# A change to a kernel

A Trainium2 kernel in raw Bass. Each change is traced through the code before it is run; then its result is given, and at the end why.

## The inputs

From the reference program:

~~~python
kernel_name = 'mk_cond_resid_d4_seqx_r8_183e9a'
~~~

The reference program's inputs, by name, type and shape:

~~~text
x: float32 [8, 128, 512]
itok_Bx16_0_63: int32 [8, 16]
itok_B_207_1644: int32 [8]
itok_B_0_4: int32 [8]
itok_B_0_7: int32 [8]
itok_B_2_6: int32 [8]
L0_cond_Wq: float32 [4096, 512]
L0_cond_Wk: float32 [1024, 512]
L0_cond_Wv: float32 [1024, 512]
L0_cond_Wo: float32 [512, 4096]
L0_cond_q_norm_w: float32 [128]
L0_cond_k_norm_w: float32 [128]
L0_cond_k_cache: float32 [64, 32, 8, 128]
L0_cond_v_cache: float32 [64, 32, 8, 128]
L1_cond_weight: float32 [512, 512]
L1_cond_lora_A: float32 [5, 512, 32]
L1_cond_lora_B_w: float32 [512, 32]
L2_cond_W: float32 [512, 512]
L2_cond_Wr: float32 [8, 512]
L2_cond_A: float32 [8, 16, 512]
L2_cond_B: float32 [8, 512, 16]
L3_cond_W_gate: float32 [1376, 512]
L3_cond_W_up: float32 [1376, 512]
L3_cond_W_down: float32 [512, 1376]
L3_cond_A_gate: float32 [1, 16, 16, 512]
L3_cond_B_gate: float32 [1, 16, 1376, 16]
L3_cond_A_up: float32 [1, 16, 16, 512]
L3_cond_B_up: float32 [1, 16, 1376, 16]
L3_cond_A_down: float32 [1, 16, 16, 1376]
L3_cond_B_down: float32 [1, 16, 512, 16]
~~~

## The kernel

This version passes the check below. Parts that the changes do not touch are left out, as marked.

~~~python
from contextlib import ExitStack
import numpy as np
import concourse.bass as bass
from concourse import mybir
F32 = mybir.dt.float32
F32R = mybir.dt.float32r
I32 = mybir.dt.int32
ALU = mybir.AluOpType
ACT = mybir.ActivationFunctionType
P = 128
B, S, HID = 8, 128, 512
D, HQ, HK = 128, 32, 8
REP = HQ // HK
PAGES, PSIZE, NPP = 64, 32, 16
CACHE = NPP * PSIZE
KEYS = CACHE + S
KC = KEYS // P
HALF = KEYS // 2
DC = HID // P
NT = HK * B
GW = (REP * DC + 2 * DC + REP * DC) * P
PIECES = 8
PW = GW // PIECES
WKV = REP * DC * P
WWO = WKV + 2 * DC * P
QKV_PIECES = -(-WWO // PW)
POS_END = 1645
EPS = 1e-6
NEG = -1e30
# ... lines 30 to 33 left out
ER = E * R2
F, R3 = 1376, 16
BR = B * R3
LORA3_SCALE = 0.5
FT = -(-F // P)
FP = FT * P
HB = B // 2
HT = HB * S
FW = (DC + 1) * P * 2 + HID + P
GU, DN = slice(0, 1280), slice(1280, 1920)
F_GATE, F_GATE_B, F_UP, F_UP_B, F_DOWN, F_DOWN_A = 0, 512, 640, 1152, 1280, 1792
def ds(i, n=1):
    return bass.ds(i, n)
def build(nc, t, out):
    ctx = ExitStack()
    with ctx:
        def sb(name, shape, dt=F32, where=ctx):
            return where.enter_context(nc.sbuf_tensor(name, shape, dt))
        def sem(name):
            return ctx.enter_context(nc.semaphore(name))
# ... lines 54 to 56 left out
        banks = ctx.enter_context(nc.psum_tensor("banks", [P, 8, 512], F32))
# ... lines 58 to 76 left out
        qt_pair = sb("qt_pair", [P, 2, REP, P], F32R, where=att)
# ... lines 78 to 160 left out
        x_hi, x_lo = sem("x_hi"), sem("x_lo")
        w_hi, w_lo = sem("w_hi"), sem("w_lo")
# ... lines 163 to 167 left out
        q_done = sem("q_done")
# ... lines 169 to 174 left out
        qt_done = sem("qt_done")
        qt_hi, qt_lo = sem("qt_hi"), sem("qt_lo")
        kvp_done = sem("kvp_done")
        kv_copied = sem("kv_copied")
# ... lines 179 to 194 left out
        o_hi, o_lo = sem("o_hi"), sem("o_lo")
# ... lines 196 to 215 left out
        GSTEPS = 11
# ... lines 217 to 230 left out
        block = ctx.enter_context(nc.Block())
        def product(e, dst, lhs, rhs, first, last):
            e.matmul(dst, lhs(0), rhs(0), start=first, stop=False)
            e.matmul(dst, lhs(0), rhs(1), start=False, stop=False)
            return e.matmul(dst, lhs(1), rhs(0), start=False, stop=last)
        def steps(e, step):
            step(0, 0)
            with e.Fori(0, (NT - PIECES - 2) // 2) as i:
                step(2 * i + 1, 1)
                step(2 * i + 2, 0)
            step(NT - PIECES - 1, 1)
            with e.Fori(0, (PIECES - 2) // 2) as i:
                step(2 * i + NT - PIECES, 0, w=False)
                step(2 * i + NT - PIECES + 1, 1, w=False)
            step(NT - 2, 0, x=False, w=False)
            step(NT - 1, 1, x=False, w=False, nxt=False)
        def tiles(e, half, step):
            odd = (half * FT) % 2
            step(1, 1 - odd)
            step(2, odd)
            with e.Fori(0, (FT - 3) // 2) as i:
                step(2 * i + 3, 1 - odd)
                step(2 * i + 4, odd)
        def settle(e, k):
            e.tensor_tensor(spare[:, k:k + 1], ident[:, 0:1], ident[:, 0:1], ALU.mult)
        @block.sync
        def _(sp):
            def load_x(n, par):
                sp.dma_start(x_raw[:, par, :], t["xT"][ds(n % B), :, :].rearrange("a p n -> p (a n)")).then_inc(s_xin[par], 16)
            def load_w(m, par):
                sp.dma_start(w_raw[:, par, :], t["w_att"][ds(m), :, :].rearrange("a p n -> p (a n)")).then_inc(s_win[par], 16)
            def load_kv(n, par, used=False):
                g, b = n // B, n % B
                _, pages = nc.values_load_multi_w_load_instructions(
                    t["pages"][ds(b), :], engines=[sp.engine], min_val=0, max_val=PAGES - 1,
                    skip_runtime_bounds_check_because="page numbers are below PAGES")
                if used:
                    sp.wait_ge(v_lo, n - 1)
                    sp.wait_ge(kt_done, n - 1)
                for j, page in enumerate(pages):
                    a = PSIZE * (j % 4)
                    sp.dma_start(kv_raw[a:a + PSIZE, par, j // 4, :],
                                 t["kv"][ds(g), ds(page), :, :].rearrange("g a s n -> s (g a n)")).then_inc(s_kvin[par], 16)
# ... lines 274 to 282 left out
            for m in range(2, 4):
                sp.wait_ge(w_lo, m - 1)
                load_w(m, m % 2)
            for b in range(B):
                sp.dma_start(trig[:, b, :], t["trig"][ds(lengths[b], S), :]).then_inc(s_trig, 16)
            sp.dma_start(wnorm, t["wnorm"].partition_broadcast(P)).then_inc(s_trig, 16)
            for m in range(4, PIECES):
                sp.wait_ge(w_lo, m - 1)
                load_w(m, m % 2)
                if m == 5:
                    load_kv(0, 0)
                    load_x(1, 1)
                if m == 6:
                    load_kv(1, 1)
            sp.wait_ge(x_lo, 1)
            load_x(2, 0)
            sp.wait_ge(w_lo, PIECES - 1)
            load_w(PIECES, 0)
            sp.dma_start(acc[:], t["x"].rearrange("b s n -> s b n")).then_inc(s_acc0, 16)
            def step(n, par, x=True, w=True):
                if w:
                    sp.wait_ge(w_lo, n + PIECES)
                    load_w(n + 1 + PIECES, 1 - par)
                if x:
                    sp.wait_ge(x_lo, n + 2)
                    load_x(n + 3, 1 - par)
                load_kv(n + 2, par, True)
# ... lines 310 to 314 left out
            for n in range(last_w, NT - 2):
                step(n, n % 2, x=n + 3 < NT, w=False)
                if n == NT - PIECES + 1:
                    _, labels = nc.values_load_multi_w_load_instructions(
                        t["label"].unsqueeze(0), engines=[sp.engine], min_val=0, max_val=4,
                        skip_runtime_bounds_check_because="indices of block 1's LoRA are below 5")
                    sp.wait_ge(added, NT - PIECES)
                    sp.dma_start(w1_raw[:], t["w12"][0]).then_inc(s_w1, 16)
                    for b in range(B):
# ... lines 324 to 326 left out
            _, loras = nc.values_load_multi_w_load_instructions(
                t["lora"].unsqueeze(0), engines=[sp.engine], min_val=0, max_val=15,
                skip_runtime_bounds_check_because="indices of the feed-forward's LoRA are below 16")
            sp.wait_ge(added, NT)
            sp.dma_start(b1_raw[0:R1], t["b1"]).then_inc(s_b1, 16)
            sp.dma_start(ra_raw[:].rearrange("p c n -> p (c n)"), t["ra"]).then_inc(s_small, 16)
# ... lines 333 to 345 left out
            def load_fw(m, ft, par):
                raw = fw_raw[par]
                def load(lo, hi, src, done):
                    sp.dma_start(raw[:, lo:hi], t["fw"][src, ds(ft), :, :].rearrange("a p n -> p (a n)")).then_inc(done, 16)
# ... lines 350 to 354 left out
                sp.dma_start(raw[:, F_UP_B:F_UP_B + P], gu_b[:, 1, ds(ft * P, P)]).then_inc(s_gu[par], 16)
                if not (isinstance(m, int) and m < 2):
                    sp.wait_ge(dn_lo, m - 1)
                load(F_DOWN, F_DOWN_A, 2, s_dn[par])
# ... lines 359 to 371 left out
        def _(pool):
            def x_low(n, par):
                pool.wait_ge(x_hi, n + 1)
                pool.tensor_tensor(x_pair[par][:, 1], x_raw[:, par, :].rearrange("p (c n) -> p c n", c=DC),
                                   x_pair[par][:, 0].bitcast(F32), ALU.subtract).then_inc(x_lo, 1)
            def w_low(m, par):
                at = (m % (2 * PIECES)) * PW
                pool.wait_ge(w_hi, m + 1)
                pool.tensor_tensor(w_pair[:, 1, ds(at, PW)], w_raw[:, par, :],
                                   w_pair[:, 0, ds(at, PW)].bitcast(F32), ALU.subtract).then_inc(w_lo, 1)
            def v_low(n, par):
                pool.wait_ge(v_hi, n + 1)
                pool.tensor_tensor(v_pair[par][:, 1], kv_raw[:, par, :, D:2 * D],
                                   v_pair[par][:, 0].bitcast(F32), ALU.subtract).then_inc(v_lo, 1)
            def q_norm(n, par):
                pool.wait_ge(q_sq, n + 1)
                settle(pool, 0)
                pool.tensor_scalar(q_se[:], q_ss[:], D * EPS, None, ALU.add).then_inc(q_eps, 1)
                pool.wait_ge(q_eps, n + 1)
                pool.tensor_tensor(q_rs[par][:], q_se[:], half_neg[:], ALU.pow).then_inc(q_rsd, 1)
            def k_norm(n):
                pool.wait_ge(k_sq, n + 1)
                settle(pool, 1)
                pool.tensor_scalar(k_se[:], k_ss[:], D * EPS, None, ALU.add).then_inc(k_eps, 1)
                pool.wait_ge(k_eps, n + 1)
                pool.tensor_tensor(k_rs[:], k_se[:], half_neg[:, 0:1], ALU.pow).then_inc(k_rsd, 1)
            def q_rotate(n):
                pool.wait_ge(q_copied, n + 1)
                if isinstance(n, int) and n == 0:
                    pool.wait_ge(tab_done, 1)
                else:
                    pool.wait_ge(q_rot, n)
                pool.tensor_tensor(q_sin[:], q_sb[:], tabs[:, ds(n % B), 1, :].broadcast_to([P, REP, D]),
                                   ALU.mult).then_inc(q_msin, 1)
                pool.wait_ge(q_mcos, n + 1)
                pool.wait_ge(q_msin, n + 1)
                h = D // 2
                pool.tensor_tensor(q_cos[:, :, 0:h], q_cos[:, :, 0:h], q_sin[:, :, h:D], ALU.add)
                pool.tensor_tensor(q_cos[:, :, h:D], q_cos[:, :, h:D], q_sin[:, :, 0:h], ALU.add).then_inc(q_rot, 1)
            pool.memset(mask[:, :, CACHE:KEYS], 0.0)
            pool.memset(half_neg[:], -0.5).then_inc(halves, 1)
            x_low(0, 0)
            for m in range(QKV_PIECES + 1):
                w_low(m, m % 2)
            pool.wait_ge(halves, 1)
            q_rotate(0)
            k_norm(0)
            q_norm(0, 0)
            x_low(1, 1)
            w_low(PIECES - 2, 0)
            def step(n, par, x=True, w=True, nxt=True):
                v_low(n, par)
                if isinstance(n, int) and n == 0:
                    w_low(PIECES - 1, 1)
                if nxt:
                    q_rotate(n + 1)
                    k_norm(n + 1)
                    q_norm(n + 1, 1 - par)
                if x:
                    x_low(n + 2, par)
                if w:
                    w_low(n + PIECES, par)
            steps(pool, step)
            pool.wait_ge(added, NT - PIECES)
            pool.memset(a1_pair[:].rearrange("p k c n -> p (k c n)").bitcast(F32), 0.0).then_inc(a1_zero, 1)
            def a1_low(b):
                pool.wait_ge(a1_hi, b + 1)
                pool.tensor_tensor(a1_pair[:, 1, :, 0:R1], a1_raw[:, ds(b), :, :].rearrange("p b c r -> p (b c) r"),
                                   a1_pair[:, 0, :, 0:R1].bitcast(F32), ALU.subtract).then_inc(a1_lo, 1)
            a1_low(0)
            with pool.Fori(1, B) as b:
                a1_low(b)
            def fw_low(m, par, cols, hi_sem, lo_sem):
                pool.wait_ge(hi_sem, m + 1)
                pool.tensor_tensor(fw_pair[par][:, 1, cols], fw_raw[par][:, cols], fw_pair[par][:, 0, cols].bitcast(F32),
                                   ALU.subtract).then_inc(lo_sem, 1)
            def ff_step(m, par):
                fw_low(m, par, GU, gu_hi, gu_lo)
                fw_low(m - 1, 1 - par, DN, dn_hi, dn_lo)
# ... lines 451 to 457 left out
        def _(act):
            def copy_q(n):
                act.wait_ge(q_done, n + 1)
                if not (isinstance(n, int) and n == 0):
                    act.wait_ge(q_mcos, n)
                    act.wait_ge(q_msin, n)
                act.activation(q_sb[:].rearrange("p h d -> p (h d)"), q_ps, ACT.Copy).then_inc(q_copied, 1)
            def square_q(n):
                act.wait_ge(q_copied, n + 1)
                for h in range(REP):
                    last = act.activation(q_ps[:, h * D:(h + 1) * D], q_sb[:, h, :], ACT.Square, accum_out=q_ss[:, h:h + 1])
                last.then_inc(q_sq, 1)
            def copy_kv(n, par):
                act.wait_ge(kvp_done, n + 1)
                if not (isinstance(n, int) and n < 2):
                    act.wait_ge(v_lo, n - 1)
                    act.wait_ge(kt_done, n - 1)
                act.activation(kv_raw[:, par, KC - 1, :], misc_ps[:, 0:2 * D], ACT.Copy).then_inc(kv_copied, 1)
                act.wait_ge(kv_copied, n + 1)
                act.activation(squares[:], kv_raw[:, par, KC - 1, 0:D], ACT.Square, accum_out=k_ss[:]).then_inc(k_sq, 1)
            def x_high(n, par):
                act.wait_ge(s_xin[par], 16 * (n // 2 + 1))
                if not (isinstance(n, int) and n < 2):
                    act.wait_ge(kvp_done, n - 1)
                act.activation(x_pair[par][:, 0], x_raw[:, par, :].rearrange("p (c n) -> p c n", c=DC),
                               ACT.Copy).then_inc(x_hi, 1)
            def v_high(n, par):
                act.wait_ge(s_kvin[par], 16 * NPP * (n // 2 + 1))
                if not (isinstance(n, int) and n < 2):
                    act.wait_ge(pv_done, n - 1)
                act.activation(v_pair[par][:, 0], kv_raw[:, par, :, D:2 * D], ACT.Copy).then_inc(v_hi, 1)
            def qt_high(n):
                act.wait_ge(qt_done, n + 1)
                act.activation(qt_pair[:, 0].rearrange("p h n -> p (h n)"), q_ps, ACT.Copy).then_inc(qt_hi, 1)
            def kt_high(n):
                act.wait_ge(kt_done, n + 1)
                act.activation(kt_pair[:, 0], kt_ps, ACT.Copy).then_inc(kt_hi, 1)
            def o_high(n):
                act.wait_ge(pv_done, n + 1)
                act.activation(o_pair[:, 0].rearrange("p h n -> p (h n)"), misc_ps, ACT.Copy).then_inc(o_hi, 1)
            def pt_high(n, h):
                act.wait_ge(t_done, REP * n + h + 1)
                act.activation(pt_pair[:, 0, h].rearrange("p c n -> p (c n)"), pt_ps, ACT.Copy).then_inc(pt_hi, 1)
            def exponent(n, par, h):
                act.wait_ge(biased, REP * n + h + 1)
                act.wait_ge(q_rsd, n + 1)
                act.activation(prob[:, h, :], prob[:, h, :], ACT.Exp, bias=nbias[:, h:h + 1],
                               scale=q_rs[par][:, h:h + 1], accum_out=psum_row[:, h:h + 1]).then_inc(exped, 1)
            def step(n, par, x=True, w=True, nxt=True):
                first = isinstance(n, int) and n == 0
                exponent(n, par, 0)
                exponent(n, par, 1)
                v_high(n, par)
                if not first:
                    o_high(n - 1)
                pt_high(n, 0)
                exponent(n, par, 2)
                if x:
                    x_high(n + 2, par)
                if nxt:
                    copy_q(n + 1)
                pt_high(n, 1)
                if nxt:
                    copy_kv(n + 1, 1 - par)
                    square_q(n + 1)
                pt_high(n, 2)
                exponent(n, par, 3)
                if nxt:
                    qt_high(n + 1)
                    kt_high(n + 1)
                pt_high(n, 3)
            x_high(0, 0)
            copy_q(0)
            copy_kv(0, 0)
            square_q(0)
            x_high(1, 1)
            qt_high(0)
            kt_high(0)
            steps(act, step)
            act.wait_ge(s_w1, 16)
            act.activation(w1_pair[:, 0].rearrange("p c n -> p (c n)"), w1_raw[:], ACT.Copy).then_inc(w1_hi, 1)
            o_high(NT - 1)
            def to_high(dst, src, done, count, hi_sem, scale=1.0):
                act.wait_ge(done, count)
                act.activation(dst, src, ACT.Copy, scale=scale).then_inc(hi_sem, 1)
            def x1t_high(b):
                to_high(x1t_pair[:, 0].rearrange("p c n -> p (c n)"), banks[:, 0, :], x1t_done, b + 1, x1t_hi)
            def x2t_high(b):
                to_high(x2t_pair[:, 0].rearrange("p c n -> p (c n)"), banks[:, 3, :], x2t_done, b + 1, x2t_hi)
            def low_high(b):
                to_high(low_pair[:, 0], banks[0:R1, 1, 0:P], low_done, b + 1, low_hi, LORA1_SCALE)
            def keep(x_sb, b, done, kept):
                to_high(acc[:, ds(b), :].rearrange("p b n -> p (b n)"), x_sb[:], done, b + 1, kept)
            def stage(b, nxt=True, after=True):
                act.wait_ge(gates, GSTEPS * b + 2)
                act.activation(expl[:], logits[:], ACT.Exp).then_inc(exp_done, 1)
                if nxt:
                    low_high(b + 1)
                    keep(x2_sb, b + 1, x2_done, x2_kept)
                to_high(hgt_pair[:, 0], banks[:, 5, 0:P], hgt_done, b + 1, hgt_hi)
                if nxt:
                    x2t_high(b + 1)
                else:
# ... lines 561 to 576 left out
            def lora_high(pair, done, n, hi_sem):
                to_high(pair[:, 0], own_f.rearrange("p b n -> p (b n)"), done, n, hi_sem)
            def gu_high(m, par):
                act.wait_ge(s_gu[par], 16 * 4 * (m // 2 + 1))
                if not (isinstance(m, int) and m < 2):
                    act.wait_ge(u_done, m - 1)
                act.activation(fw_pair[par][:, 0, GU], fw_raw[par][:, GU], ACT.Copy).then_inc(gu_hi, 1)
# ... lines 584 to 587 left out
            gu_high(0, 0)
            stage(B - 2, after=False)
            stage(B - 1, nxt=False, after=False)
            act.wait_ge(x3t_lo, B)
            act.wait_ge(s_ffs, 16 * 6 * B)
            act.activation(db_pair[:, 0], d_b[:], ACT.Copy).then_inc(db_hi, 1)
            def dn_high(m, par):
                act.wait_ge(s_dn[par], 16 * 2 * (m // 2 + 1))
                if not (isinstance(m, int) and m < 2):
                    act.wait_ge(down_done, m - 1)
                act.activation(fw_pair[par][:, 0, DN], fw_raw[par][:, DN], ACT.Copy).then_inc(dn_hi, 1)
            def swish(m, par):
                act.wait_ge(g_done, m + 1)
                act.activation(sig, g_ps, ACT.Sigmoid).then_inc(sig_done, 1)
                to_high(act_pair[par][:, 0], act_f, act_done, m + 1, act_hi)
            def ff_step(m, par):
                gu_high(m, par)
                dn_high(m - 1, 1 - par)
                swish(m - 1, 1 - par)
# ... lines 607 to 617 left out
        def _(dve):
            def q_times_cos(n):
                dve.wait_ge(q_copied, n + 1)
                if not (isinstance(n, int) and n == 0):
                    dve.wait_ge(qt_done, n)
                dve.tensor_tensor(q_cos[:], q_sb[:], tabs[:, ds(n % B), 0, :].broadcast_to([P, REP, D]),
                                  ALU.mult).then_inc(q_mcos, 1)
            def k_rope(n, par):
                dve.wait_ge(k_rsd, n + 1)
                for k, dst in enumerate((k_cos, k_sin)):
                    dve.scalar_tensor_tensor(out=dst[:], in0=kv_raw[:, par, KC - 1, 0:D], scalar=k_rs[:, 0:1],
                                             in1=tabs[:, ds(n % B), 2 + k, :].rearrange("p a d -> p (a d)"),
                                             op0=ALU.mult, op1=ALU.mult).then_inc(k_mul, 1)
                dve.wait_ge(k_mul, 2 * n + 2)
                h = D // 2
                dst = kv_raw[:, par, KC - 1, 0:D]
                dve.tensor_tensor(dst[:, 0:h], k_cos[:, 0:h], k_sin[:, h:D], ALU.add)
                dve.tensor_tensor(dst[:, h:D], k_cos[:, h:D], k_sin[:, 0:h], ALU.add).then_inc(k_rot, 1)
            def low(hi_sem, count, pair, src, lo_sem):
                dve.wait_ge(hi_sem, count)
                dve.tensor_tensor(pair[1], src, pair[0].bitcast(F32), ALU.subtract).then_inc(lo_sem, 1)
            def qt_low(n):
                low(qt_hi, n + 1, [qt_pair[:, k].rearrange("p h n -> p (h n)") for k in range(2)], q_ps, qt_lo)
            def kt_low(n):
                low(kt_hi, n + 1, [kt_pair[:, k] for k in range(2)], kt_ps, kt_lo)
            def o_low(n):
                low(o_hi, n + 1, [o_pair[:, k].rearrange("p h n -> p (h n)") for k in range(2)], misc_ps, o_lo)
            def pt_low(n, h):
                low(pt_hi, REP * n + h + 1, [pt_pair[:, k, h].rearrange("p c n -> p (c n)") for k in range(2)],
                    pt_ps, pt_lo)
            def mask_max(n, par, h):
                dve.wait_ge(scored, REP * n + h + 1)
                if h == 0:
                    dve.wait_ge(mask_done, n + 1)
                if not (isinstance(n, int) and n == 0):
                    dve.wait_ge(t_done, REP * (n - 1) + h + 1)
                settle(dve, 12 + h)
                two = prob[:, h, :].rearrange("p (a n) -> p a n", a=2)
                dve.tensor_tensor_reduce(out=two, in0=score_ps[h % 2][:, :, 0:HALF],
                                         in1=mask[:, par, :].rearrange("p (a n) -> p a n", a=2),
                                         scale=1.0, scalar=-3e38, op0=ALU.add, op1=ALU.max,
                                         accum_out=smax[:, h:h + 1]).then_inc(masked, 1)
                dve.wait_ge(masked, REP * n + h + 1)
                dve.wait_ge(q_rsd, n + 1)
                dve.tensor_scalar(nbias[:, h:h + 1], smax[:, h:h + 1], q_rs[par][:, h:h + 1], -1.0,
                                  ALU.mult, ALU.mult).then_inc(biased, 1)
            def normalise(n, h):
                dve.wait_ge(exped, REP * n + h + 1)
                dve.reciprocal(rsum[:, h:h + 1], psum_row[:, h:h + 1]).then_inc(recip, 1)
                dve.wait_ge(recip, REP * n + h + 1)
                dve.tensor_scalar(prob[:, h, :], prob[:, h, :], rsum[:, h:h + 1], None,
                                  ALU.mult).then_inc(normed, 1)
            def make_mask(n, par):
                if not (isinstance(n, int) and n < 2):
                    dve.wait_ge(masked, REP * (n - 1))
                dve.tensor_scalar(mask[:, par, 0:CACHE], iota[:], seq_f[:, ds(n % B)], NEG, ALU.is_ge,
                                  ALU.mult).then_inc(mask_done, 1)
            def w_high(m, par):
                dve.wait_ge(s_win[par], 16 * (m // 2 + 1))
                if not (isinstance(m, int) and m < PIECES):
                    dve.wait_ge(kvp_done, m - PIECES + 1)
                dve.tensor_scalar(w_pair[:, 0, ds((m % (2 * PIECES)) * PW, PW)], w_raw[:, par, :], 1.0, None,
                                  ALU.mult).then_inc(w_hi, 1)
            def add_attention(n):
                dve.wait_ge(wo_done, n + 1)
                dst = acc[:, ds(n % B), :].rearrange("p a n -> p (a n)")
                dve.tensor_tensor(dst, misc_ps, dst, ALU.add).then_inc(added, 1)
            for m in range(QKV_PIECES):
                w_high(m, m % 2)
            dve.wait_ge(s_trig, 16 * (B + 1))
            h = D // 2
            cos, sin = trig[:, :, 0:h], trig[:, :, h:D]
            for k in range(2):
                scale = 1.0 if k == 0 else float(D) ** 0.5
                for j, (src, sign, tab) in enumerate(((cos, 1, 0), (cos, 1, 0), (sin, 1, 1), (sin, -1, 1))):
                    half = slice(h * (j % 2), h * (j % 2) + h)
                    last = dve.scalar_tensor_tensor(
                        out=tabs[:, :, 2 * k + tab, half], in0=src, scalar=sign * scale,
                        in1=wnorm[:, k, half].unsqueeze(1).broadcast_to([P, B, h]), op0=ALU.mult, op1=ALU.mult)
            last.then_inc(tab_done, 1)
            w_high(QKV_PIECES, QKV_PIECES % 2)
            dve.wait_ge(s_const, 48)
            dve.tensor_copy(seq_f[:], seq_i[:]).then_inc(seq_done, 1)
            dve.wait_ge(seq_done, 1)
            dve.wait_ge(halves, 1)
            make_mask(0, 0)
            dve.wait_ge(tab_done, 1)
            q_times_cos(0)
            k_rope(0, 0)
            qt_low(0)
            kt_low(0)
            w_high(PIECES - 2, 0)
            def step(n, par, x=True, w=True, nxt=True):
                first = isinstance(n, int) and n == 0
                mask_max(n, par, 0)
                mask_max(n, par, 1)
                normalise(n, 0)
                normalise(n, 1)
                if first:
                    w_high(PIECES - 1, 1)
                if nxt:
                    make_mask(n + 1, 1 - par)
                if not first:
                    o_low(n - 1)
                mask_max(n, par, 2)
                pt_low(n, 0)
                normalise(n, 2)
                if w:
                    w_high(n + PIECES, par)
                if nxt:
                    q_times_cos(n + 1)
                pt_low(n, 1)
                mask_max(n, par, 3)
                if nxt:
                    k_rope(n + 1, 1 - par)
                pt_low(n, 2)
                normalise(n, 3)
                if nxt:
                    qt_low(n + 1)
                    kt_low(n + 1)
                if not first:
                    add_attention(n - 1)
                pt_low(n, 3)
                if first:
                    dve.wait_ge(s_acc0, 16)
            def flat(ap):
                return ap.rearrange("p c n -> p (c n)")
            steps(dve, step)
            low(w1_hi, 1, [flat(w1_pair[:, k]) for k in range(2)], w1_raw[:], w1_lo)
            o_low(NT - 1)
            add_attention(NT - 1)
            def begin_a(b):
                if isinstance(b, int) and b == 0:
                    dve.wait_ge(s_a1, 16 * B)
                    dve.wait_ge(a1_zero, 1)
                else:
                    dve.wait_ge(low_done, b)
                    dve.wait_ge(x2_done, b)
                dve.tensor_scalar(a1_pair[:, 0, :, 0:R1], a1_raw[:, ds(b), :, :].rearrange("p b c r -> p (b c) r"),
                                  1.0, None, ALU.mult).then_inc(a1_hi, 1)
                dve.tensor_scalar(x1_sb[:], acc[:, ds(b), :].rearrange("p b n -> p (b n)"), 1.0, None,
                                  ALU.mult).then_inc(x1_done, 1)
            def x1t_low(b):
                low(x1t_hi, b + 1, [flat(x1t_pair[:, k]) for k in range(2)], banks[:, 0, :], x1t_lo)
            def lora1_low(b):
                dve.wait_ge(low_hi, b + 1)
                dve.scalar_tensor_tensor(out=low_pair[:, 1], in0=banks[0:R1, 1, 0:P], scalar=LORA1_SCALE,
                                         in1=low_pair[:, 0].bitcast(F32), op0=ALU.mult,
                                         op1=ALU.subtract).then_inc(low_lo, 1)
            def end_a(b):
                dve.wait_ge(y1_done, b + 1)
                if not (isinstance(b, int) and b == 0):
                    dve.wait_ge(x2_kept, b)
                dve.tensor_tensor(x2_sb[:], banks[:, 2, :], x1_sb[:], ALU.add).then_inc(x2_done, 1)
            def gate_start(b):
                n = GSTEPS * b
                dve.wait_ge(hl_done, b + 1)
                dve.tensor_tensor(logits[:], banks[:, 4, 0:E], lbias[:, ds(b), :].rearrange("p b e -> p (b e)"),
                                  ALU.add).then_inc(gates, 1)
                dve.wait_ge(gates, n + 1)
                dve.tensor_reduce(top[:], logits[:], mybir.AxisListType.X, ALU.max).then_inc(top_done, 1)
                dve.wait_ge(top_done, b + 1)
                dve.tensor_scalar(logits[:], logits[:], top[:], None, ALU.subtract).then_inc(gates, 1)
# ... lines 781 to 806 left out
            def end_b(b):
                dve.wait_ge(y2_done, b + 1)
                dve.wait_ge(x2_kept, b + 1)
                if not (isinstance(b, int) and b == 0):
                    dve.wait_ge(x3_kept, b)
                dve.tensor_tensor(x3_sb[:], banks[:, 6, :], acc[:, ds(b), :].rearrange("p b n -> p (b n)"),
                                  ALU.add).then_inc(x3_done, 1)
            def x2t_low(b):
                low(x2t_hi, b + 1, [flat(x2t_pair[:, k]) for k in range(2)], banks[:, 3, :], x2t_lo)
            def stage(b, nxt=True, after=True):
                gate_start(b)
                gate_end(b)
# ... lines 819 to 833 left out
            def own(src, half):
                return dve.tensor_tensor(own_f, src.rearrange("p (b n) -> p b n", b=HB),
                                         own_rows[:, half * HB:(half + 1) * HB].unsqueeze(2).broadcast_to([P, HB, S]),
                                         ALU.mult)
            def gate_up_lora(n, bank=tg_ps, used=None):
                dve.wait_ge(tg_done, n + 1)
                if used:
                    dve.wait_ge(*used)
                own(bank, n // 2).then_inc(tg_own, 1)
                low(tg_hi, n + 1, [tg_pair[n % 2][:, j] for j in range(2)], own_f.rearrange("p b n -> p (b n)"), tg_lo)
# ... lines 844 to 870 left out
            for k in range(2):
                low(ga_hi, k + 1, [ga_pair[k][:, j] for j in range(2)], ga_f[:, k], ga_lo)
            stage(B - 2, after=False)
            stage(B - 1, nxt=False, after=False)
            def gated(m, par):
                dve.wait_ge(sig_done, m + 1)
                dve.tensor_tensor(gsig, g_ps, sig, ALU.mult).then_inc(gsig_done, 1)
                dve.wait_ge(gsig_done, m + 1)
                dve.wait_ge(u_done, m + 1)
                if not (isinstance(m, int) and m == 0):
                    dve.wait_ge(act_lo, m)
                dve.tensor_tensor(act_f, u_ps, gsig, ALU.mult).then_inc(act_done, 1)
                low(act_hi, m + 1, [act_pair[par][:, k] for k in range(2)], act_f, act_lo)
            def down_lora(half, used):
                dve.wait_ge(down_done, (half + 1) * FT)
                dve.wait_ge(*used)
                own(t_ps, half).then_inc(td_own, 1)
                low(td_hi, half + 1, [td_pair[:, j] for j in range(2)], own_f.rearrange("p b n -> p (b n)"), td_lo)
            def add_ffn(half):
                for b in range(half * HB, (half + 1) * HB):
                    dve.wait_ge(ffn_done, b + 1)
                    dve.tensor_tensor(acc[:, b, :], ffn_bank[b % HB], acc[:, b, :], ALU.add).then_inc(ffn_added, 1)
            gate_up_lora(1, banks[:, 1, :], (tg_lo, 1))
            low(db_hi, 1, [db_pair[:, k] for k in range(2)], d_b[:], db_lo)
            gated(0, 0)
            tiles(dve, 0, gated)
            gate_up_lora(2, used=(tg_lo, 2))
            down_lora(0, (tg_lo, 3))
            gate_up_lora(3, used=(td_lo, 1))
            gated(FT, FT % 2)
            add_ffn(0)
            tiles(dve, 1, lambda ft, par: gated(FT + ft, par))
            down_lora(1, (tg_lo, 4))
            add_ffn(1)
        @block.tensor
        def _(pe):
            def group_at(n):
                return ((n // B) % 2) * GW
            def project_q(n, par, part):
                if part == 0:
                    pe.wait_ge(x_lo, n + 1)
                    pe.wait_ge(w_lo, (n // B) * PIECES + QKV_PIECES)
                    if not (isinstance(n, int) and n == 0):
                        pe.wait_ge(qt_lo, n)
                at = group_at(n)
                for c in range(2 * part, 2 * part + 2):
                    last = product(pe, q_ps, lambda k: x_pair[par][:, k, c, :],
                                   lambda k: w_pair[:, k, ds(at + c * REP * P, REP * P)], c == 0, c == DC - 1)
                if part == 1:
                    last.then_inc(q_done, 1)
            def project_kv(n, par):
                if isinstance(n, int) and n == 1:
                    pe.wait_ge(kv_copied, 1)
                elif not (isinstance(n, int) and n == 0):
                    pe.wait_ge(o_lo, n - 1)
                at = group_at(n) + WKV
                for c in range(DC):
                    last = product(pe, misc_ps[:, 0:2 * D], lambda k: x_pair[par][:, k, c, :],
                                   lambda k: w_pair[:, k, ds(at + c * 2 * D, 2 * D)], c == 0, c == DC - 1)
                last.then_inc(kvp_done, 1)
            def transpose_q(n):
                pe.wait_ge(q_rot, n + 1)
                pe.wait_ge(q_sq, n + 1)
                for h in range(REP):
                    last = pe.transpose(q_ps[:, h * P:(h + 1) * P], q_cos[:, h, :], ident[:])
                last.then_inc(qt_done, 1)
            def transpose_cached_k(n, par):
                pe.wait_ge(s_kvin[par], 16 * NPP * (n // 2 + 1))
                if not (isinstance(n, int) and n == 0):
                    pe.wait_ge(masked, REP * (n - 1) + 3)
                for c in range(KC - 1):
                    pe.transpose(kt_ps[:, c * P:(c + 1) * P], kv_raw[:, par, c, 0:D], ident[:])
            def transpose_new_k(n, par):
                pe.wait_ge(k_rot, n + 1)
                pe.transpose(kt_ps[:, CACHE:KEYS], kv_raw[:, par, KC - 1, 0:D], ident[:]).then_inc(kt_done, 1)
            def scores(n, h):
                if h == 0:
                    pe.wait_ge(qt_lo, n + 1)
                    pe.wait_ge(kt_lo, n + 1)
                elif h > 1:
                    pe.wait_ge(masked, REP * n + h - 1)
                elif not (isinstance(n, int) and n == 0):
                    pe.wait_ge(masked, REP * n)
                for a in range(2):
                    last = product(pe, score_ps[h % 2][:, a, 0:HALF], lambda k: qt_pair[:, k, h, :],
                                   lambda k: kt_pair[:, k, a * HALF:(a + 1) * HALF], True, True)
                last.then_inc(scored, 1)
            def transpose_p(n, h):
                pe.wait_ge(normed, REP * n + h + 1)
                if not (isinstance(n, int) and n == 0 and h == 0):
                    pe.wait_ge(pt_lo, REP * n + h)
                for c in range(KC):
                    last = pe.transpose(pt_ps[:, c * P:(c + 1) * P], prob[:, h, c * P:(c + 1) * P], ident[:])
                last.then_inc(t_done, 1)
            def values(n, par):
                pe.wait_ge(pt_lo, REP * (n + 1))
                pe.wait_ge(v_lo, n + 1)
                for c in range(KC):
                    last = product(pe, misc_ps.rearrange("p (h n) -> p h n", h=REP),
                                   lambda k: v_pair[par][:, k, c, :], lambda k: pt_pair[:, k, :, c, :],
                                   c == 0, c == KC - 1)
                last.then_inc(pv_done, 1)
            def project_out(n, part, steady=True):
                if part == 0:
                    pe.wait_ge(o_lo, n + 1)
                    if steady:
                        pe.wait_ge(kv_copied, n + 3)
                    pe.wait_ge(w_lo, (n // B) * PIECES + PIECES)
                at = group_at(n) + WWO
                for h in range(2 * part, 2 * part + 2):
                    last = product(pe, misc_ps, lambda k: o_pair[:, k, h, :],
                                   lambda k: w_pair[:, k, ds(at + h * HID, HID)], h == 0, h == REP - 1)
                if part == 1:
                    last.then_inc(wo_done, 1)
            def step(n, par, x=True, w=True, nxt=True):
                first = isinstance(n, int) and n == 0
                scores(n, 0)
                scores(n, 1)
                if not first:
                    values(n - 1, 1 - par)
                scores(n, 2)
                transpose_p(n, 0)
                if nxt:
                    project_q(n + 1, 1 - par, 0)
                    project_q(n + 1, 1 - par, 1)
                transpose_p(n, 1)
                if nxt:
                    project_kv(n + 1, 1 - par)
                scores(n, 3)
                transpose_p(n, 2)
                if not first:
                    project_out(n - 1, 0, nxt)
                if nxt:
                    transpose_cached_k(n + 1, 1 - par)
                    transpose_q(n + 1)
                    transpose_new_k(n + 1, 1 - par)
                if not first:
                    project_out(n - 1, 1)
                transpose_p(n, 3)
            pe.wait_ge(s_const, 48)
            project_q(0, 0, 0)
            project_q(0, 0, 1)
            project_kv(0, 0)
            transpose_cached_k(0, 0)
            transpose_q(0)
            transpose_new_k(0, 0)
            steps(pe, step)
            values(NT - 1, 1)
            project_out(NT - 1, 0, False)
            project_out(NT - 1, 1)
            def transpose4(bank, src):
                for c in range(DC):
                    last = pe.transpose(bank[:, c * P:(c + 1) * P], src[:, c * P:(c + 1) * P], ident[:])
                return last
            def linear(dst, xt, w, stop):
                for c in range(DC):
                    last = product(pe, dst, lambda k: xt[:, k, c, :], lambda k: w[:, k, c, :], c == 0,
                                   stop and c == DC - 1)
                return last
            def x1_transpose(b):
                pe.wait_ge(x1_done, b + 1)
                transpose4(banks[:, 0, :], x1_sb).then_inc(x1t_done, 1)
            def lora1(b):
                pe.wait_ge(x1t_lo, b + 1)
                pe.wait_ge(a1_lo, b + 1)
                for c in range(DC):
                    last = product(pe, banks[:, 1, 0:P], lambda k: a1_pair[:, k, c, :], lambda k: x1t_pair[:, k, c, :],
                                   c == 0, c == DC - 1)
                last.then_inc(low_done, 1)
            def block1(b):
                linear(banks[:, 2, :], x1t_pair, w1_pair, False)
                pe.wait_ge(low_lo, b + 1)
                product(pe, banks[:, 2, :], lambda k: low_pair[:, k, :], lambda k: b1_pair[:, k, :],
                        False, True).then_inc(y1_done, 1)
            def x2_transpose(b):
                pe.wait_ge(x2_done, b + 1)
                transpose4(banks[:, 3, :], x2_sb).then_inc(x2t_done, 1)
            def tokens(half):
                return slice(half * HT, (half + 1) * HT)
            def gate_up_lora(half, k, bank=tg_ps):
                if half == 0:
                    pe.wait_ge(ga_lo, k + 1)
                    pe.wait_ge(x3t_lo, HB)
                elif k == 0:
                    pe.wait_ge(x3t_lo, B)
                else:
                    pe.wait_ge(tg_own, 2 * half + k)
                for c in range(DC):
                    last = product(pe, bank, lambda j: ga_pair[k][:, j, c, :], lambda j: x3t_pair[:, j, c, tokens(half)],
                                   c == 0, c == DC - 1)
                last.then_inc(tg_done, 1)
            def stage(b, nxt=True, after=True):
                pe.wait_ge(x2t_lo, b + 1)
                linear(banks[:, 4, 0:E + ER], x2t_pair, ra_pair, True).then_inc(hl_done, 1)
                if nxt:
                    lora1(b + 1)
                    block1(b + 1)
                else:
                    linear(banks[:, 6, :], x2t_pair, w2_pair, False)
                    gate_up_lora(0, 0, banks[:, 0, :])
                pe.wait_ge(gates, GSTEPS * b + GSTEPS)
                pe.transpose(banks[:, 5, 0:P], hg[:].rearrange("p e r -> p (e r)"), ident[:]).then_inc(hgt_done, 1)
                if nxt:
                    pe.wait_ge(w2_lo, 1)
                    linear(banks[:, 6, :], x2t_pair, w2_pair, False)
                    x2_transpose(b + 1)
                else:
                    gate_up_lora(0, 1, banks[:, 1, :])
                pe.wait_ge(hgt_lo, b + 1)
                product(pe, banks[:, 6, :], lambda k: hgt_pair[:, k, :], lambda k: b2_pair[:, k, :],
                        False, True).then_inc(y2_done, 1)
                if after:
                    x1_transpose(b + 2)
# ... lines 1084 to 1097 left out
            def gate_up(half, m, par):
                pe.wait_ge(gu_lo, m + 1)
                for k, dst, at, at_b, sem_read, sem_done in ((0, g_ps, F_GATE, F_GATE_B, gsig_done, g_done),
# ... lines 1101 to 1108 left out
                    product(pe, dst, lambda j: fw_pair[par][:, j, at_b:at_b + P], lambda j: tg_pair[k][:, j, :],
                            False, True).then_inc(sem_done, 1)
            def down(m, par, start=False, stop=False):
                pe.wait_ge(dn_lo, m + 1)
                pe.wait_ge(act_lo, m + 1)
# ... lines 1114 to 1123 left out
            def down_lora(half):
                pe.wait_ge(td_lo, half + 1)
                for j in range(HB):
                    product(pe, ffn_bank[j], lambda k: td_pair[:, k, j * S:(j + 1) * S], lambda k: db_pair[:, k, :],
                            False, True).then_inc(ffn_done, 1)
            def ff_tiles(half):
                def ff_step(ft, par):
                    gate_up(half, half * FT + ft, par)
                    down(half * FT + ft - 1, 1 - par, start=isinstance(ft, int) and ft == 1)
                tiles(pe, half, ff_step)
# ... lines 1134 to 1144 left out
def rope_rows():
    inv = (1.0 / 10000.0 ** (np.arange(0, D, 2, dtype=np.float64) / D)).astype(np.float32)
    pos = np.arange(POS_END - 1 + S, dtype=np.float32)
    angle = (pos[:, None] * inv[None, :]).astype(np.float64)
    return np.concatenate([np.cos(angle), np.sin(angle)], 1).astype(np.float32)
def kernel(**inputs):
# ... lines 1151 to 1154 left out
    def by_partition(w, cols):
        return w.reshape(cols, DC, P).transpose(2, 1, 0)
# ... lines 1157 to 1178 left out
    def padded(a, axis):
        wide = [(0, 0)] * a.ndim
        wide[axis] = (0, FP - F)
        return np.pad(a, wide)
# ... lines 1183 to 1204 left out
    t = {k: nc.dram_tensor(f"in_{k}", v.shape, mybir.dt.from_np(v.dtype), kind="ExternalInput").ap()
         for k, v in arrays.items()}
    out = nc.dram_tensor("out_x", (B, S, HID), F32, kind="ExternalOutput").ap()
# ... lines 1208 to 1211 left out
~~~

## The check

Each version is built for the chip and then run in the instruction-level simulator with its race detector on. The run must end, and the outputs must be finite and agree with the reference within bounds. A version can fail by a data race, a semaphore race, a deadlock, NaN or inf, wrong values, a read of memory that it has not written, or a refusal by the build. The simulator fills memory that was never written with NaN and refuses most reads of bytes that still belong to an earlier tile.

## Change 1, to the kernel above

~~~diff
--- before.py
+++ after.py
@@ -414,19 +414,19 @@
             for m in range(QKV_PIECES + 1):
                 w_low(m, m % 2)
             pool.wait_ge(halves, 1)
+            k_norm(0)
             q_rotate(0)
-            k_norm(0)
             q_norm(0, 0)
             x_low(1, 1)
             w_low(PIECES - 2, 0)
             def step(n, par, x=True, w=True, nxt=True):
+                if nxt:
+                    k_norm(n + 1)
+                    q_rotate(n + 1)
+                    q_norm(n + 1, 1 - par)
                 v_low(n, par)
                 if isinstance(n, int) and n == 0:
                     w_low(PIECES - 1, 1)
-                if nxt:
-                    q_rotate(n + 1)
-                    k_norm(n + 1)
-                    q_norm(n + 1, 1 - par)
                 if x:
                     x_low(n + 2, par)
                 if w:
@@ -478,7 +478,7 @@
             def x_high(n, par):
                 act.wait_ge(s_xin[par], 16 * (n // 2 + 1))
                 if not (isinstance(n, int) and n < 2):
-                    act.wait_ge(kvp_done, n - 1)
+                    act.wait_ge(q_done, n - 1)
                 act.activation(x_pair[par][:, 0], x_raw[:, par, :].rearrange("p (c n) -> p c n", c=DC),
                                ACT.Copy).then_inc(x_hi, 1)
             def v_high(n, par):
@@ -507,33 +507,34 @@
                 first = isinstance(n, int) and n == 0
                 exponent(n, par, 0)
                 exponent(n, par, 1)
+                if not first:
+                    pt_high(n - 1, 3)
+                if nxt:
+                    copy_kv(n + 1, 1 - par)
+                    copy_q(n + 1)
+                    square_q(n + 1)
                 v_high(n, par)
+                exponent(n, par, 2)
+                if x:
+                    x_high(n + 2, par)
                 if not first:
                     o_high(n - 1)
                 pt_high(n, 0)
-                exponent(n, par, 2)
-                if x:
-                    x_high(n + 2, par)
-                if nxt:
-                    copy_q(n + 1)
-                pt_high(n, 1)
-                if nxt:
-                    copy_kv(n + 1, 1 - par)
-                    square_q(n + 1)
-                pt_high(n, 2)
-                exponent(n, par, 3)
                 if nxt:
                     qt_high(n + 1)
                     kt_high(n + 1)
-                pt_high(n, 3)
+                pt_high(n, 1)
+                exponent(n, par, 3)
+                pt_high(n, 2)
             x_high(0, 0)
+            copy_kv(0, 0)
             copy_q(0)
-            copy_kv(0, 0)
             square_q(0)
             x_high(1, 1)
             qt_high(0)
             kt_high(0)
             steps(act, step)
+            pt_high(NT - 1, 3)
             act.wait_ge(s_w1, 16)
             act.activation(w1_pair[:, 0].rearrange("p c n -> p (c n)"), w1_raw[:], ACT.Copy).then_inc(w1_hi, 1)
             o_high(NT - 1)
@@ -702,8 +703,8 @@
             dve.wait_ge(halves, 1)
             make_mask(0, 0)
             dve.wait_ge(tab_done, 1)
+            k_rope(0, 0)
             q_times_cos(0)
-            k_rope(0, 0)
             qt_low(0)
             kt_low(0)
             w_high(PIECES - 2, 0)
@@ -712,37 +713,39 @@
                 mask_max(n, par, 0)
                 mask_max(n, par, 1)
                 normalise(n, 0)
+                if not first:
+                    pt_low(n - 1, 3)
                 normalise(n, 1)
+                if nxt:
+                    k_rope(n + 1, 1 - par)
+                    q_times_cos(n + 1)
+                mask_max(n, par, 2)
                 if first:
                     w_high(PIECES - 1, 1)
+                if w:
+                    w_high(n + PIECES, par)
                 if nxt:
                     make_mask(n + 1, 1 - par)
+                normalise(n, 2)
                 if not first:
                     o_low(n - 1)
-                mask_max(n, par, 2)
                 pt_low(n, 0)
-                normalise(n, 2)
-                if w:
-                    w_high(n + PIECES, par)
-                if nxt:
-                    q_times_cos(n + 1)
+                if nxt:
+                    qt_low(n + 1)
+                mask_max(n, par, 3)
+                if nxt:
+                    kt_low(n + 1)
                 pt_low(n, 1)
-                mask_max(n, par, 3)
-                if nxt:
-                    k_rope(n + 1, 1 - par)
-                pt_low(n, 2)
                 normalise(n, 3)
-                if nxt:
-                    qt_low(n + 1)
-                    kt_low(n + 1)
                 if not first:
                     add_attention(n - 1)
-                pt_low(n, 3)
+                pt_low(n, 2)
                 if first:
                     dve.wait_ge(s_acc0, 16)
             def flat(ap):
                 return ap.rearrange("p c n -> p (c n)")
             steps(dve, step)
+            pt_low(NT - 1, 3)
             low(w1_hi, 1, [flat(w1_pair[:, k]) for k in range(2)], w1_raw[:], w1_lo)
             o_low(NT - 1)
             add_attention(NT - 1)
@@ -906,23 +909,19 @@
         def _(pe):
             def group_at(n):
                 return ((n // B) % 2) * GW
-            def project_q(n, par, part):
-                if part == 0:
-                    pe.wait_ge(x_lo, n + 1)
-                    pe.wait_ge(w_lo, (n // B) * PIECES + QKV_PIECES)
-                    if not (isinstance(n, int) and n == 0):
-                        pe.wait_ge(qt_lo, n)
+            def project_q(n, par):
+                if not (isinstance(n, int) and n == 0):
+                    pe.wait_ge(qt_lo, n)
                 at = group_at(n)
-                for c in range(2 * part, 2 * part + 2):
+                for c in range(DC):
                     last = product(pe, q_ps, lambda k: x_pair[par][:, k, c, :],
                                    lambda k: w_pair[:, k, ds(at + c * REP * P, REP * P)], c == 0, c == DC - 1)
-                if part == 1:
-                    last.then_inc(q_done, 1)
+                last.then_inc(q_done, 1)
             def project_kv(n, par):
+                pe.wait_ge(x_lo, n + 1)
+                pe.wait_ge(w_lo, (n // B) * PIECES + QKV_PIECES)
                 if isinstance(n, int) and n == 1:
                     pe.wait_ge(kv_copied, 1)
-                elif not (isinstance(n, int) and n == 0):
-                    pe.wait_ge(o_lo, n - 1)
                 at = group_at(n) + WKV
                 for c in range(DC):
                     last = product(pe, misc_ps[:, 0:2 * D], lambda k: x_pair[par][:, k, c, :],
@@ -962,62 +961,60 @@
                 for c in range(KC):
                     last = pe.transpose(pt_ps[:, c * P:(c + 1) * P], prob[:, h, c * P:(c + 1) * P], ident[:])
                 last.then_inc(t_done, 1)
-            def values(n, par):
+            def values(n, par, steady=True):
                 pe.wait_ge(pt_lo, REP * (n + 1))
                 pe.wait_ge(v_lo, n + 1)
+                if steady:
+                    pe.wait_ge(kv_copied, n + 3)
                 for c in range(KC):
                     last = product(pe, misc_ps.rearrange("p (h n) -> p h n", h=REP),
                                    lambda k: v_pair[par][:, k, c, :], lambda k: pt_pair[:, k, :, c, :],
                                    c == 0, c == KC - 1)
                 last.then_inc(pv_done, 1)
-            def project_out(n, part, steady=True):
-                if part == 0:
+            def project_out(n, heads):
+                if heads[0] == 0:
                     pe.wait_ge(o_lo, n + 1)
-                    if steady:
-                        pe.wait_ge(kv_copied, n + 3)
                     pe.wait_ge(w_lo, (n // B) * PIECES + PIECES)
                 at = group_at(n) + WWO
-                for h in range(2 * part, 2 * part + 2):
+                for h in heads:
                     last = product(pe, misc_ps, lambda k: o_pair[:, k, h, :],
                                    lambda k: w_pair[:, k, ds(at + h * HID, HID)], h == 0, h == REP - 1)
-                if part == 1:
+                if heads[-1] == REP - 1:
                     last.then_inc(wo_done, 1)
             def step(n, par, x=True, w=True, nxt=True):
                 first = isinstance(n, int) and n == 0
                 scores(n, 0)
                 scores(n, 1)
                 if not first:
-                    values(n - 1, 1 - par)
+                    transpose_p(n - 1, 3)
+                if nxt:
+                    project_kv(n + 1, 1 - par)
+                    project_q(n + 1, 1 - par)
                 scores(n, 2)
+                if not first:
+                    values(n - 1, 1 - par, nxt)
                 transpose_p(n, 0)
                 if nxt:
-                    project_q(n + 1, 1 - par, 0)
-                    project_q(n + 1, 1 - par, 1)
+                    transpose_q(n + 1)
+                    transpose_cached_k(n + 1, 1 - par)
+                    transpose_new_k(n + 1, 1 - par)
+                scores(n, 3)
                 transpose_p(n, 1)
-                if nxt:
-                    project_kv(n + 1, 1 - par)
-                scores(n, 3)
+                if not first:
+                    project_out(n - 1, (0, 1, 2))
                 transpose_p(n, 2)
                 if not first:
-                    project_out(n - 1, 0, nxt)
-                if nxt:
-                    transpose_cached_k(n + 1, 1 - par)
-                    transpose_q(n + 1)
-                    transpose_new_k(n + 1, 1 - par)
-                if not first:
-                    project_out(n - 1, 1)
-                transpose_p(n, 3)
+                    project_out(n - 1, (3,))
             pe.wait_ge(s_const, 48)
-            project_q(0, 0, 0)
-            project_q(0, 0, 1)
             project_kv(0, 0)
+            project_q(0, 0)
             transpose_cached_k(0, 0)
+            transpose_new_k(0, 0)
             transpose_q(0)
-            transpose_new_k(0, 0)
             steps(pe, step)
-            values(NT - 1, 1)
-            project_out(NT - 1, 0, False)
-            project_out(NT - 1, 1)
+            transpose_p(NT - 1, 3)
+            values(NT - 1, 1, False)
+            project_out(NT - 1, range(REP))
             def transpose4(bank, src):
                 for c in range(DC):
                     last = pe.transpose(bank[:, c * P:(c + 1) * P], src[:, c * P:(c + 1) * P], ident[:])
~~~

### Trace

1. Hunks in order.
- Pool: `k_norm` moves before `q_rotate`, and both plus `q_norm` move before `v_low`.
- ACT `x_high`: the wait on `kvp_done` becomes `q_done`, guarding `x_pair`.
- ACT step: `pt_high(n-1, 3)` moves into the next step. `copy_kv`/`copy_q`/`square_q` come earlier, and `qt_high`/`kt_high` now come before `exponent(n, 3)`.
- DVE: `k_rope` comes before `q_times_cos`, `pt_low(.., 3)` is delayed by a step, `qt_low(n+1)` precedes `mask_max(n, par, 3)`, and `kt_low(n+1)` follows it.
- PE: `project_q` is whole. `project_kv` goes first, takes the `x_lo`/`w_lo` waits and loses `o_lo`. `values` takes `kv_copied`. `project_out` is split (0,1,2)/(3). The transposes of step n+1 now precede `scores(n, 3)`.

2. Does the prologue move? QKV_PIECES = ceil(3072/640) = 5. PE `project_kv(0)` waits `x_lo` 1 and `w_lo` 5, which Pool supplies with its first `w_low` calls. ACT `copy_kv(0)` gives `k_sq` 1, Pool `k_norm(0)` gives `k_rsd` 1, and DVE `k_rope(0)` gives `k_rot`. Then `copy_q(0)`, `q_times_cos(0)` and `q_rotate(0)` give `q_rot` 1. PE's `transpose_new_k(0)` then `transpose_q(0)` match that order. No cycle.

3. Does step 0 move? PE issues scores 0 and 1, then `project_kv(1)` (`x_lo` 2, `kv_copied` 1) and `project_q(1)` (`qt_lo` 1). ACT, after two exponents, runs `copy_kv(1)`, so Pool reaches `k_rsd` 2. DVE `k_rope(1)` follows `normalise(0, 1)`, and `q_times_cos(1)` lets Pool's `q_rotate(1)` finish with `q_rot` 2. `scores(0, 2)` needs `masked` 1. `transpose_p(0, 0)` needs `normed` 1. `transpose_q(1)` needs `q_rot` 2 and `q_sq` 2, and `transpose_cached_k(1)` needs `masked` 3 from `mask_max(0, 2)`, which DVE reaches after `q_times_cos(1)`. All are reachable.

4. Is `x_pair` still protected? `x_high(n+2)` waits `q_done` n+1. `project_q(n)` increments it, and `project_kv(n)` precedes it in PE program order. The Trainium skill says matmuls complete in program order, so `q_done` covers both readers. Closed.

5. Does `misc_ps` lose its guard with `o_lo` gone? `project_kv(n+1)` must follow `add_attention(n-2)`. It stands after `transpose_p(n-1, 3)`, which waits `pt_lo` 4(n-1)+3, that is `pt_low(n-1, 2)`. On DVE, `pt_low(n-1, 2)` is issued after `add_attention(n-2)`, and the engine is FIFO with its increments on the instructions. For n = 2 that is `pt_lo` 7 after `add_attention(0)`. For n = 1, `kv_copied` held the previous reader in step 0. `values(n-1)` waits `kv_copied` n+2, which is `copy_kv(n+1)`. Closed. The last `values(31, 1, False)` has no pending KV projection.

6. Are `pt_pair` and `pt_ps` safe with head 3 delayed? `transpose_p(n, 0)` waits `pt_lo` 4n, which is `pt_low(n-1, 3)`. `pt_high(n, 0)` waits `t_done` 4n+1, and PE issues that transpose after `values(n-1)`, the last reader of `pt_pair`. `mask_max(n, 3)` waits `t_done` 4n before rewriting `prob` head 3. Closed by those waits.

7. Is `qt_pair` still free when step n+1's Q is copied into it? It has one buffer: `qt_pair = sb("qt_pair", [P, 2, REP, P], ...)`, where the 2 is high/low. `qt_high(n+1)` waits only `qt_done` n+2. In the old PE order `scores(n, 3)` stood before `transpose_q(n+1)`, so `qt_done` n+2 implied all four score products of step n had read `qt_pair`.

8. In the new order, at n = 0, PE issues `transpose_p(0, 0)`, `transpose_q(1)` (`qt_done` 2), `transpose_cached_k(1)`, `transpose_new_k(1)` (`kt_done` 2), then `scores(0, 3)`. ACT issues `exponent(0, 2)`, `x_high(2)`, `pt_high(0, 0)`, then `qt_high(1)`. The waits before it are `biased` 3, `q_rsd` 1, `s_xin[0]` 32, `q_done` 1, `t_done` 1 and `qt_done` 2, none of which comes from `scores(0, 3)`. That call later reads `qt_pair[:, k, 3, :]` with only `masked` 2 as its wait. ACT writes all of `qt_pair[:, 0]` with nothing ordering it against this read.

9. Could the low half or a later line order it? `qt_low(1)` waits `qt_hi` 2 and stands before DVE's `mask_max(0, 0, 3)`, whose `scored` 4 wait comes too late. So `qt_pair[:, 1]` is unordered as well.

10. Does the same happen to `kt_pair`? `kt_high(1)` waits `kt_done` 2, incremented just before `scores(0, 3)`, and rewrites `kt_pair[:, 0]`, which is indexed with no parity. `kt_low(1)` comes after `mask_max(0, 0, 3)` and so is ordered, but the high half is not. The same pattern repeats at every n through 30. Only n = 31 lacks it, since `nxt` is False.

11. Does the remaining PSUM use add anything? The allocation lines for `kt_ps` and `score_ps` are left out. `transpose_cached_k(n+1)` waits `masked` 4n+3, which protects the even score region through head 2. `scores(n, 3)` uses `score_ps[1]`.

12. Step 0 shows no blocking cycle before the conflict. The first expected failure is ACT writing `qt_pair` for step 1 while PE's `scores(0, 3)` read is unordered with it, with `kt_pair` close behind. Values would also be wrong if Q of step 1 arrives first, but the race detector should report the unordered access first.

Verdict before the run: it fails with a data race (chance of passing: 4 in 100).

### Result

The version failed with a data race.

~~~text
RaceCondition: Single-core race (core 0)
WRITE(qt_pair) without proper synchronization with prior op READ(qt_pair) which is PE instruction #94, but this WRITE is only synchronized with PE instructions through #84.
Prior Instruction I-5008 :  PE Matmult out=[dt.float32@banks_set+1536:[[4096, 128], [1, 320]]] in=[dt.float32r@kt_pair_set+960:[[1280, 128], [1, 320]], dt.float32r@qt_pair_set+384:[[1024, 128], [1, 128]]] start_tensor_calc=False stop_tensor_calc=False tile_size=(128, 128) tile_position=(0, 0) 
Current Instruction I-2875 : ACT Activation wait:S[qt_done]>=2 out=[dt.float32r@qt_pair_set:[[1024, 128], [1, 512]]] in=[dt.float32@banks_set+3072:[[4096, 128], [1, 512]], 0, 1, 0] func=ActivationFunctionType.Copy  update:S[qt_hi]++1
~~~

## Trying a fix

Step 8 found it: PE #94 is `scores(0, 3)` reading `qt_pair_set+384`; ACT's `qt_done` 2 reaches only #84, in `transpose_q(1)`. Making `qt_high` wait for `scored` keeps PE's new order and, through ACT order, also covers step 10's `kt_high`.

~~~diff
--- before.py
+++ after.py
@@ -489,4 +489,6 @@
             def qt_high(n):
                 act.wait_ge(qt_done, n + 1)
+                if not (isinstance(n, int) and n == 0):
+                    act.wait_ge(scored, REP * n)
                 act.activation(qt_pair[:, 0].rearrange("p h n -> p (h n)"), q_ps, ACT.Copy).then_inc(qt_hi, 1)
             def kt_high(n):
~~~

`qt_high(n + 1)` now waits for `scored` 4n + 4, the last read of both pairs; `qt_low` follows through `qt_hi`, and `kt_high` follows in ACT order. `scores(n, 3)` needs `masked` 4n + 2 and the transposes before it, none of which awaits a later ACT instruction, so no cycle appears. The `misc_ps`, `x_pair` and `w_pair` reuse also recounts cleanly. Left-out lines and a fault hidden by this one remain the risk. Chance of passing: 86 in 100.

The patched version passed the check.

The pass confirms that waiting for `scored` cures the `qt_pair` race with PE's new order kept; it was not run on a chip. `kt_high` has the added order only because it follows `qt_high` on ACT; no run tested that pair alone. The wait gives up the overlap of ACT's `qt_high(n + 1)` with PE's `scores(n, 3)`, which a single buffer does not allow. Moving `scores(n, 3)` ahead of the three transposes is another place to mend.

## Why change 1 failed

A single-buffered operand may be rewritten by another engine only after a wait that covers its last reader. In the original kernel `scores(n, 3)` stood before `transpose_q(n + 1)`. The Trainium skill's TensorE page says matmuls complete in program order, so `qt_done` covered those reads, and `kt_done` likewise. A chip is exposed too: no semaphore stops ScalarE from overwriting head 3 of Q before PE reads it (not run).

The trace in hindsight. The verdict was right. Steps 7 and 8 decided it, with the exact pair and `qt_done` 2. Step 10 is false in "every n through 30" and "Only n = 31 lacks it": NT = HK * B = 64, so the pattern runs through n = 62 and only 63 lacks it. Step 5's `values(31, 1, False)` is `values(63, 1, False)`. Step 5 is also false in "For n = 1, `kv_copied` held the previous reader in step 0": that wait is `kv_copied` 1, for `copy_kv(0)`. `copy_kv(1)` is covered through `k_rot` 2 in `transpose_new_k(1)`. The second fault, `kt_pair`, was not reported; the patched version lacks it, since `kt_high` comes after the new `scored` wait on ACT. Step 11 rested on left-out bank lines and said so.

To carry over. When reordering PE calls around one whose semaphore releases a single-buffered operand for rewriting, check that every matmul still reading that operand is issued before the one that increments, or that the rewrite is ordered after that matmul in another way.
